# A change to a kernel

A Trainium2 kernel in Tile. Each change is traced through the code before it is run; then its result is given, and at the end why.

## The inputs

From the reference program:

~~~python
kernel_name = 'mk_adj_seq_d2_adj_256_3fcf72'
def setup_inputs(seed: int = 0):
    np.random.seed(seed)
    _w = jnp.asarray
    def _rec_inputs():
        import jax
        import jax.numpy as jnp
        _gk = jax.random.key(seed)
        x = -0.0002928 + 1 * jax.random.normal(jax.random.fold_in(_gk, 1), (16, 1024, 256), jnp.float32)
        _w = (1.0 + jnp.arange(1024, dtype=jnp.float32)) ** -0.5
        _w = _w / _w.mean()
        _pij = jnp.clip(0.0078125 * _w[:, None] * _w[None, :], 0.0, 1.0)
        _a = jax.random.uniform(jax.random.fold_in(_gk, 2), (1024, 1024)) < _pij
        _a = jnp.logical_or(_a, jnp.swapaxes(_a, -1, -2))
        _a = jnp.logical_or(_a, jnp.eye(1024, dtype=bool))
        _af = _a.astype(jnp.float32)
        _af = _af * jax.random.uniform(jax.random.fold_in(_gk, 3), (1024, 1024), jnp.float32, 0.05, 5.41998)
        adj = _af
        return x, adj
    x, adj = _rec_inputs()
    def _L0_gnn_setup():
        import jax, jax.numpy as jnp
        import numpy as np
        B, N, D_IN, D_OUT = (4, 4096, 256, 256)
        key = jax.random.key(seed)
        k1, k2, k3, k4, k5 = jax.random.split(key, 5)
        return {'data': jax.random.normal(k1, (B, N, D_IN), dtype=jnp.float32), 'bias1': jax.random.normal(k2, (N, N), dtype=jnp.float32), 'W1': jax.random.normal(k3, (D_OUT, D_IN), dtype=jnp.float32) * (1.0 / np.sqrt(D_IN)), 'W2': jax.random.normal(k4, (D_OUT,), dtype=jnp.float32) * (1.0 / np.sqrt(D_OUT)), 'b2': jax.random.normal(k5, (1,), dtype=jnp.float32) * 0.01, 'bias2': jnp.zeros((D_OUT,), dtype=jnp.float32)}
    _L0_gnn_all = _L0_gnn_setup()
    _L0_gnn_in = {k: v for k, v in _L0_gnn_all.items() if k in ('W1', 'W2', 'b2', 'bias2', )}
    del _L0_gnn_all
    def _L1_gnn_setup():
        import jax, jax.numpy as jnp
        import numpy as np
        B, C, D = (16, 128, 256)
        key = jax.random.key(seed)
        ks = jax.random.split(key, 12)
        s = 0.05
        return {'h_t': jax.random.normal(ks[0], (B, C, D), jnp.float32), 'A_a': jax.random.normal(ks[1], (C, C), jnp.float32) * s, 'A_m': jax.random.normal(ks[2], (C, C), jnp.float32) * s, 'W1': jax.random.normal(ks[3], (2 * D, D), jnp.float32) * s, 'b1': jax.random.normal(ks[4], (D,), jnp.float32) * s, 'W2': jax.random.normal(ks[5], (D, 1), jnp.float32) * s, 'b2': jax.random.normal(ks[6], (1,), jnp.float32) * s, 'Wa': jax.random.normal(ks[7], (D, D), jnp.float32) * s, 'ba': jax.random.normal(ks[8], (D,), jnp.float32) * s, 'Wm': jax.random.normal(ks[9], (D, D), jnp.float32) * s, 'bm': jax.random.normal(ks[10], (D,), jnp.float32) * s, 'beta1': jnp.float32(1.0), 'beta2': jnp.float32(1.0), 'beta3': jnp.float32(1.0)}
    _L1_gnn_all = _L1_gnn_setup()
    _L1_gnn_in = {k: v for k, v in _L1_gnn_all.items() if k in ('W1', 'b1', 'W2', 'b2', 'Wa', 'ba', 'Wm', 'bm', 'beta1', 'beta2', 'beta3', )}
    del _L1_gnn_all
    return {
        "x": x,
        "adj": adj,
        "L0_gnn_W1": _L0_gnn_in["W1"],
        "L0_gnn_W2": _L0_gnn_in["W2"],
        "L0_gnn_b2": _L0_gnn_in["b2"],
        "L0_gnn_bias2": _L0_gnn_in["bias2"],
        "L1_gnn_W1": _L1_gnn_in["W1"],
        "L1_gnn_b1": _L1_gnn_in["b1"],
        "L1_gnn_W2": _L1_gnn_in["W2"],
        "L1_gnn_b2": _L1_gnn_in["b2"],
        "L1_gnn_Wa": _L1_gnn_in["Wa"],
        "L1_gnn_ba": _L1_gnn_in["ba"],
        "L1_gnn_Wm": _L1_gnn_in["Wm"],
        "L1_gnn_bm": _L1_gnn_in["bm"],
        "L1_gnn_beta1": _L1_gnn_in["beta1"],
        "L1_gnn_beta2": _L1_gnn_in["beta2"],
        "L1_gnn_beta3": _L1_gnn_in["beta3"],
    }
~~~

## The kernel

This version passes the check below. Parts that the changes do not touch are left out, as marked.

~~~python
from contextlib import ExitStack
import concourse.bass as bass
import concourse.tile as tile
from concourse import mybir
from concourse.masks import make_identity
from concourse._compat import with_exitstack
F32 = mybir.dt.float32
AF = mybir.ActivationFunctionType
ALU = mybir.AluOpType
AX = mybir.AxisListType
PSUM = bass.MemoryType.PSUM
P = 128
BANK = 512
GRP = 32
SLOPE = 0.01
NEG = -1.0
BIG = 3.0e38
SPAN = 5000.0
GV = 8
G = 4
W = 8
WIDTHS = (8,) * 13 + (7, 6, 5, 4, 3, 3, 2, 1)
TILES = len(WIDTHS)
SLOTS = [(t, s) for t, width in enumerate(WIDTHS) for s in range(width)]
# ... lines 25 to 30 stand in the diff
def dense_layers(
    ctx: ExitStack,
    tc: tile.TileContext,
    x: bass.AP,
    adj: bass.AP,
    g0_W1: bass.AP,
    g0_W2: bass.AP,
    g0_b2: bass.AP,
    g0_bias2: bass.AP,
    g1_W1: bass.AP,
# ... lines 41 to 51 left out
):
    nc = tc.nc
    B, N, D = x.shape
    C = N // P
    H = D // P
    V = N // BANK
    const = ctx.enter_context(tc.tile_pool(name="const", bufs=1))
    xpool = ctx.enter_context(tc.tile_pool(name="xpool", bufs=1))
    ppool = ctx.enter_context(tc.tile_pool(name="ppool", bufs=4, space=PSUM))
    ident = const.tile([P, P], F32, name="ident")
    make_identity(nc, ident)
    ones = const.tile([P, P], F32, name="ones")
# ... lines 64 to 67 left out
    w1_in = const.tile([P, H, D], F32, name="w1_in")
    nc.sync.dma_start(out=w1_in, in_=g0_W1.rearrange("(h p) i -> p h i", p=P))
    nc.scalar.dma_start(out=x_sb, in_=x_view[0])
    def rows(src, name):
        t = const.tile([P, src.shape[0]], F32, name=name)
        nc.gpsimd.dma_start(out=t, in_=src.partition_broadcast(P))
        return t
    w2_bc = rows(g0_W2, "w2_bc")
    b2_0 = rows(g0_b2, "b2_0")
    bias2_bc = rows(g0_bias2, "bias2_bc")
    adj_sb = const.tile([P, C, N], F32, name="adj_sb")
# ... lines 79 to 81 left out
    wuv = const.tile([P, 2 * H, D], F32, name="wuv")
    nc.sync.dma_start(out=wuv, in_=g1_W1.rearrange("(h p) k -> p h k", p=P))
    wa = const.tile([P, H, D], F32, name="wa")
    nc.sync.dma_start(out=wa, in_=g1_Wa.rearrange("(h p) e -> p h e", p=P))
    wm = const.tile([P, H, D], F32, name="wm")
    nc.sync.dma_start(out=wm, in_=g1_Wm.rearrange("(h p) e -> p h e", p=P))
    b1_col = const.tile([P, H, 1], F32, name="b1_col")
    nc.gpsimd.dma_start(out=b1_col, in_=g1_b1.rearrange("(h p o) -> p h o", p=P, o=1))
    band = const.tile([P, H, 2 * GRP - 1], F32, name="band")
    nc.gpsimd.memset(band, 0.0)
    w2_col = const.tile([P, H, 1], F32, name="w2_col")
    nc.gpsimd.dma_start(out=w2_col, in_=g1_W2.rearrange("(h p) o -> p h o", p=P))
    nc.gpsimd.tensor_copy(band[:, :, GRP - 1 : GRP], w2_col)
    b2_1 = rows(g1_b2, "b2_1")
    be1 = rows(beta1, "be1")
    be2 = rows(beta2, "be2")
    be3 = rows(beta3, "be3")
    bz = rows(g1_ba, "ba_bc")
    bm_bc = rows(g1_bm, "bm_bc")
    nc.vector.tensor_scalar(bm_bc, bm_bc, be3, None, ALU.mult)
    nc.vector.scalar_tensor_tensor(bz, bz, be2, bm_bc, ALU.mult, ALU.add)
    nc.vector.tensor_scalar(wa, wa, be2, None, ALU.mult)
    nc.vector.tensor_scalar(wm, wm, be3, None, ALU.mult)
    w1T = const.tile([P, H, D], F32, name="w1T")
    for i in range(H):
# ... lines 107 to 109 left out
        nc.vector.tensor_copy(w1T[:, i, :], pt[:, :D])
    work = ctx.enter_context(tc.tile_pool(name="work", bufs=1))
    soft = ctx.enter_context(tc.tile_pool(name="soft", bufs=2))
    hid = ctx.enter_context(tc.tile_pool(name="hid", bufs=8))
    spool = ctx.enter_context(tc.tile_pool(name="spool", bufs=2, space=PSUM))
# ... lines 115 to 119 left out
    def transposed(src, name, tag):
        t = work.tile([P, H, N], F32, name=name, tag=tag)
# ... lines 122 to 133 left out
    def batch(b, following):
        xT = transposed(x_sb, "xT", "t0")
        xb = work.tile([P, C, D], F32, name="xb", tag="t1")
        for c in range(C):
            nc.gpsimd.tensor_add(xb[:, c, :], x_sb[:, c, :], bias2_bc)
        if following is not None:
            nc.sync.dma_start(out=x_sb, in_=x_view[following])
        feats = work.tile([P, C, D], F32, name="feats", tag="t2")
        f1 = work.tile([P, C], F32, name="f1")
        for c in range(C):
            pf = ppool.tile([P, BANK], F32, tag="ps", name="pf")
            for h in range(H):
                nc.tensor.matmul(
                    pf[:, :D],
                    lhsT=xT[:, h, c * P : (c + 1) * P],
                    rhs=w1T[:, h, :],
# ... lines 150 to 158 left out
        frow = work.tile([P, N], F32, name="frow")
# ... lines 160 to 169 left out
        hn = work.tile([P, C, D], F32, name="hn")
        for c in range(C):
            e = soft.tile([P, N], F32, name="e")
# ... lines 173 to 198 left out
        hT = transposed(hn, "hT", "t0")
        pu = work.tile([P, H, N], F32, name="pu")
        pw = work.tile([P, H, N], F32, name="pw")
        for k in range(H):
            for g in range(V):
                for which in range(2):
                    pp = ppool.tile([P, BANK], F32, tag="ps", name="pp")
                    for h in range(H):
                        nc.tensor.matmul(
                            pp,
                            lhsT=wuv[:, which * H + h, k * P : (k + 1) * P],
                            rhs=hT[:, h, g * BANK : (g + 1) * BANK],
# ... lines 211 to 218 left out
        mT = work.tile([P, H, N], F32, name="mT")
        for h in range(H):
            for g in range(V):
# ... lines 222 to 231 left out
                nc.vector.tensor_tensor(mT[:, h, cols], pm, hT[:, h, cols], ALU.mult)
        sa = work.tile([P, C, N], F32, name="sa")
        for c in range(C):
            ps = spool.tile([P, V, BANK], F32, name="ps_s")
            for r in range(GRP):
                for k in range(H):
                    hs = []
                    for j in range(P // GRP):
                        u = c * P + j * GRP + r
                        hd = hid.tile([P, N], F32, name="hd")
# ... lines 242 to 247 left out
                        hs.append(hd)
# ... lines 249 to 261 left out
        aT = work.tile([P, H, N], F32, name="aT", tag="t1")
# ... lines 263 to 275 left out
        z = work.tile([P, C, D], F32, name="z", tag="t2")
        for c in range(C):
# ... lines 278 to 280 left out
            for t, w in ((mT, wm), (aT, wa)):
# ... lines 282 to 296 left out
class Timetable:
    def __init__(self):
        self.entries = []
        self.now = 0.0
    def at(self, time, emit):
        self.entries.append((time, len(self.entries), emit))
    def matmuls(self, columns, emit):
        self.at(self.now, emit)
        self.now += columns * 4 / 2400
        return self.now
# ... lines 307 to 310 left out
def edge_layers(
    ctx: ExitStack,
# ... lines 313 to 318 left out
    g0_bias2: bass.AP,
# ... lines 320 to 332 left out
):
    nc = tc.nc
    B, N, D = x.shape
    C = N // P
    H = D // P
    NG = B // G
    I32 = mybir.dt.int32
    const = ctx.enter_context(tc.tile_pool(name="const", bufs=1))
    dram = ctx.enter_context(tc.tile_pool(name="dram", bufs=1, space=bass.MemoryType.DRAM))
    p1 = ctx.enter_context(tc.tile_pool(name="p1", bufs=4, space=PSUM))
    p2 = ctx.enter_context(tc.tile_pool(name="p2", bufs=2, space=PSUM))
    ctx.enter_context(tc.manual_schedule())
    ident = const.tile([P, P], F32, name="ident")
    make_identity(nc, ident)
    adj_sb = const.tile([P, C, N], F32, name="adj_sb")
# ... lines 348 to 353 stand in the diff
    list_stack = ExitStack()
    keep = list_stack.enter_context(tc.tile_pool(name="lists", bufs=1, side="right"))
    keys = list_stack.enter_context(tc.tile_pool(name="keys", bufs=2, side="right"))
    held = {}
    def load_x(b):
        held[b] = xs.tile([P, C, D], F32, name="xh")
        nc.sync.dma_start(out=held[b], in_=x_view[b])
    w1_in = keep.tile([P, H, D], F32, name="w1_in")
    nc.sync.dma_start(out=w1_in, in_=g0_W1.rearrange("(h p) i -> p h i", p=P))
    def rows(src, name, pool=const):
        t = pool.tile([P, src.shape[0]], F32, name=name)
        nc.scalar.dma_start(out=t, in_=src.partition_broadcast(P))
        return t
    b2_0 = rows(g0_b2, "b2_0")
    load_x(0)
    for c in range(C):
        nc.sync.dma_start(out=adj_sb[:, c, :], in_=adj_view[:, c, :])
    w2_col0 = const.tile([P, H, 1], F32, name="w2_col0")
    nc.scalar.dma_start(out=w2_col0, in_=g0_W2.rearrange("(h p o) -> p h o", p=P, o=1))
    w2_k = keep.tile([P, H], F32, name="w2_k")
    nc.scalar.dma_start(out=w2_k, in_=g1_W2.rearrange("(h p) o -> p (h o)", p=P))
    b1_k = keep.tile([P, H], F32, name="b1_k")
    nc.scalar.dma_start(out=b1_k, in_=g1_b1.rearrange("(h p) -> p h", p=P))
    uv_in = keep.tile([P, 2, H, D], F32, name="uv_in")
    for i in range(2):
        nc.scalar.dma_start(
# ... lines 380 to 390 stand in the diff
    be3 = rows(beta3, "be3")
    bz = rows(g1_ba, "ba_bc")
    bm_bc = rows(g1_bm, "bm_bc", keep)
    nc.vector.tensor_scalar(bm_bc, bm_bc, be3, None, ALU.mult)
    nc.vector.scalar_tensor_tensor(bz, bz, be2, bm_bc, ALU.mult, ALU.add)
    nc.vector.tensor_scalar(wa, wa, be2, 0.5, ALU.mult, ALU.mult)
    nc.vector.tensor_scalar(wm, wm, be3, None, ALU.mult)
    b2_h = const.tile([P, 1], F32, name="b2_h")
    nc.vector.tensor_scalar(b2_h, b2_1, 0.5, None, ALU.mult)
    b2_s = const.tile([P, 1], F32, name="b2_s")
    nc.vector.tensor_scalar(b2_s, b2_0, SLOPE, None, ALU.mult)
    w2_rep = keep.tile([P, H, P], F32, name="w2_rep")
# ... lines 403 to 410 stand in the diff
            nc.tensor.transpose(pt[:, o * P : (o + 1) * P], w1_in[:, o, i * P : (i + 1) * P], ident)
        nc.vector.tensor_copy(w1T[:, i, :D], pt[:, :D])
        pw = p1.tile([P, BANK], F32, tag="p1", name="pw")
        for o in range(H):
            nc.tensor.matmul(
                pw[:, :P],
                lhsT=w1_in[:, o, i * P : (i + 1) * P],
                rhs=w2_rep[:, o, :],
                start=(o == 0),
                stop=(o == H - 1),
            )
        nc.vector.tensor_copy(wrow[:, i, :], pw[:, :P])
        nc.vector.tensor_copy(w1T[:, i, D : D + 1], pw[:, :1])
    upper = const.tile([P, P], F32, name="upper")
    nc.gpsimd.memset(upper, 1.0)
    nc.gpsimd.affine_select(
        out=upper,
        in_=upper,
        pattern=[[1, P]],
        compare_op=ALU.is_gt,
        fill=0.0,
        base=0,
        channel_multiplier=-1,
    )
# ... lines 435 to 442 stand in the diff
            number, [[P, H]], base=0, channel_multiplier=1, allow_small_or_imprecise_dtypes=True
        )
        across = keep.tile([P, R], F32, name="across")
        nc.gpsimd.iota(
            across, [[1, R]], base=0, channel_multiplier=0, allow_small_or_imprecise_dtypes=True
        )
        up = keep.tile([P, H], F32, name="up")
        nc.vector.tensor_scalar(up, w2_k, 0.0, None, ALU.is_ge)
        ps = p1.tile([P, BANK], F32, tag="p1", name="ps")
# ... lines 452 to 468 left out
        to_place = keep.tile([P, 2, H, R], F32, name="to_place")
# ... lines 470 to 484 left out
        for i in range(2):
# ... lines 486 to 495 left out
            for h in range(H):
                pw = p1.tile([P, BANK], F32, tag="p1", name="pw")
                for k in range(H):
                    nc.tensor.matmul(
                        pw[:, :R],
# ... lines 501 to 505 left out
                nc.scalar.copy(wuv[:, i, h, :], pw[:, :R])
        pw = p1.tile([P, BANK], F32, tag="p1", name="pw")
        for k in range(H):
            nc.tensor.matmul(
                pw[:, :R],
                lhsT=b1_rep[:, k, :],
                rhs=to_place[:, 0, k, :],
                start=(k == 0),
                stop=(k == H - 1),
            )
        nc.vector.tensor_copy(bu, pw[:, :R])
        nc.vector.memset(bu[:, HALF - 1 : HALF], -BIG)
    table_d = dram.tile([TILES * P, W + 1], F32, name="table_d")
    sa_d = [dram.tile([N * N, G], F32, name=f"sa_d{i}") for i in range(NG)]
# ... lines 520 to 531 stand in the diff
    f_least = const.tile([P, C], F32, name="f_least")
    nc.vector.memset(f_least, BIG)
    def edges():
        lists = 1 + C
        most = max(ROUNDS)
        skip = float(1 << 20)
        rev = keep.tile([P, N], F32, name="rev")
        hub = keep.tile([P, N // SEGS], F32, name="hub")
        rev_h = keep.tile([P, N // SEGS], F32, name="rev_h")
        count = keep.tile([P, lists], F32, name="count")
# ... lines 542 to 546 left out
        at = keep.tile([P, lists, most], I32, name="at")
        recs = [keep.tile([P, r, W + 1], F32, name=f"rec{n}") for n, r in enumerate(ROUNDS)]
        def prepare():
            nc.sync.dma_start(
                out=table_d.rearrange("(p t) f -> p (t f)", p=P), in_=zero[:, : TILES * (W + 1)]
            )
            for q in range(SEGS):
                part = slice(q * HUB, (q + 1) * HUB)
                nc.gpsimd.iota(
                    rev_h[part],
                    [[-P, C], [-1, HUB]],
                    base=N - HUB * q,
# ... lines 559 to 565 left out
            for to, pattern, first in (
                (rev, [[-1, N]], N),
# ... lines 568 to 570 left out
            ):
                nc.gpsimd.iota(
                    to,
                    pattern,
                    base=first,
# ... lines 576 to 581 left out
            for n, rounds in enumerate(ROUNDS):
# ... lines 583 to 592 left out
        def counted(n):
            seen = keys.tile([P, N], F32, name="key", tag="key")
# ... lines 595 to 606 left out
        def placed():
# ... lines 608 to 613 left out
            pieces = keep.tile([P, W, lists], F32, name="pieces")
            full = pieces[:, 0, :]
# ... lines 616 to 618 left out
            nc.vector.tensor_tensor(
                pieces[:, 1:, :],
# ... lines 621 to 625 left out
            flat = pieces.rearrange("p k l -> p (k l)")
# ... lines 627 to 644 left out
            nc.vector.tensor_tensor(short, begin[:, 1:, :], pieces[:, 1:, :], ALU.mult)
# ... lines 646 to 648 left out
            some = keep.tile([P, lists], F32, name="some")
# ... lines 650 to 675 left out
        def keyed(n):
            key = keys.tile([P, N], F32, name="key", tag="key")
            if n == 0:
                key = key[:, : N // SEGS]
# ... lines 680 to 687 left out
        def listed(n, r):
# ... lines 689 to 702 left out
            tc.declare_no_dep(dma.ins, group="table", reason="rows of their own")
            tc.add_to_no_dep_group("table", dma.ins)
        tab = keep.tile([P, TILES, W + 1], F32, name="tab")
        def decode():
# ... lines 707 to 710 left out
            nc.vector.tensor_scalar(v, key, -1.0, float(N), ALU.mult, ALU.add)
            nc.vector.tensor_scalar(v, v, float(N - 1), None, ALU.min)
            nc.vector.tensor_copy(idx_v, v)
            flat = keep.tile([P, TILES, W], F32, name="flat")
            nc.vector.scalar_tensor_tensor(
                flat,
                tab[:, :, W].unsqueeze(2).to_broadcast([P, TILES, W]),
                float(N),
# ... lines 719 to 722 left out
            none = keep.tile([P, TILES, W], F32, name="none")
            nc.vector.tensor_scalar(none, key, 0.0, float(2 * N * N), ALU.is_equal, ALU.mult)
            nc.vector.tensor_tensor(flat, flat, none, ALU.add)
            nc.vector.tensor_copy(idx_s, flat)
        prepare()
        sorted_columns()
        for n in range(lists):
            times.at(36.0 + 1.2 * n, lambda n=n: counted(n))
        times.at(50.0, placed)
        time = 66.0
# ... lines 733 to 742 stand in the diff
        for q in range(C):
            nc.tensor.transpose(
                pt[:, q * P : (q + 1) * P], held[b][:, q, h * P : (h + 1) * P], ident
            )
    def keep_turned(b, h):
        if h == 0:
            st["xT"] = work.tile([P, H, N], F32, name="xT")
            nc.scalar.copy(st["xT"][:, h, :], st.pop(("turn", b, h)))
        else:
            nc.vector.tensor_copy(st["xT"][:, h, :], st.pop(("turn", b, h)))
    def add_bias(b):
        nc.vector.tensor_tensor(
            held[b], held[b], bias2_bc.unsqueeze(1).to_broadcast([P, C, D]), ALU.add
        )
    def rows_of_f(b):
        pr = st["pr"] = p2.tile([P, 2 * BANK], F32, tag="p2", name="pr")
        for k in range(2):
            for h in range(H):
                nc.tensor.matmul(
                    pr[:, k * BANK : (k + 1) * BANK],
                    lhsT=wrow[:, h, :],
# ... lines 764 to 767 left out
    def keep_f(b):
        frow = st["frow"] = work.tile([P, N], F32, name="frow")
        nc.scalar.activation(frow, st.pop("pr"), AF.Identity, bias=b2_0)
        gb = st["gb"] = work.tile([P, 1], F32, name="gb")
        nc.vector.tensor_reduce(gb, frow, AX.X, ALU.max)
        nc.vector.tensor_scalar(gb, gb, -SLOPE, b2_s, ALU.mult, ALU.add)
    def features(b, c2):
        pf = st["pf", c2] = p2.tile([P, 2, BANK], F32, tag="p2", name="pf")
        for i in range(2):
            c = 2 * c2 + i
            for h in range(H):
                nc.tensor.matmul(
                    pf[:, i, : D + 1],
                    lhsT=st["xT"][:, h, c * P : (c + 1) * P],
                    rhs=w1T[:, h, :],
# ... lines 783 to 785 left out
    def keep_features(b, c2):
        if c2 == 0:
            st["feats", b] = two.tile([P, C, D + 1], F32, name="feats")
            st["f99"] = work.tile([P, C], F32, name="f99")
# ... lines 790 to 792 left out
        )
        nc.scalar.activation(
            feats[:, 2 * c2 : 2 * c2 + 2, D], pf[:, :, D], AF.Exp, bias=st["gb"], scale=SLOPE
        )
        for i in range(2):
            c = 2 * c2 + i
            nc.scalar.activation(
                feats[:, c, :D], pf[:, i, :D], AF.Copy, scale=feats[:, c, D : D + 1]
            )
        if c2 == C // 2 - 1:
# ... lines 803 to 809 stand in the diff
    def add_adj(b, c):
        e = st["e", b, c]
        top = st["top", b, c] = two.tile([P, 1], F32, name="top")
        nc.vector.tensor_tensor_reduce(
            e, e, adj_sb[:, c, :], -1.0, BIG, ALU.add, ALU.min, accum_out=top
        )
    def exponentials(b, c):
        e = st["e", b, c]
        nc.scalar.activation(e, e, AF.Exp, bias=st.pop(("top", b, c)), scale=-1.0)
    def turn_e(b, c):
# ... lines 820 to 823 left out
    def keep_eT(b, c):
        eT = st["eT", b, c] = two.tile([P, C, P], F32, name="eT")
# ... lines 826 to 837 left out
    def keep_h(b, c):
        pv = st.pop(("pv", b, c))
        inv = two.tile([P, 1], F32, name="inv")
        nc.vector.reciprocal(inv, pv[:, D : D + 1])
        hn = held[b][:, c, :]
        nc.vector.scalar_tensor_tensor(hn, pv[:, :D], inv, hn, ALU.mult, ALU.add)
    def turn_h(b, i):
        ph = st["ph"] = p1.tile([P, H, 2 * P], F32, tag="p1", name="ph")
        for h in range(H):
            for k in range(2):
                nc.tensor.transpose(
                    ph[:, h, k * P : (k + 1) * P],
                    held[b][:, 2 * i + k, h * P : (h + 1) * P],
                    ident,
                )
    def keep_hT(b, i):
        half, at = divmod(2 * i * P, BANK)
        if at == 0:
            st["hT", b, half] = work.tile([P, H, BANK], F32, name=f"hT{half}")
        st["hTi", b, i] = st["hT", b, half][:, :, at : at + 2 * P]
        nc.scalar.copy(st["hTi", b, i], st.pop("ph"))
    def end(b, i, side, k):
        pp = st["pp", side, k] = p1.tile([P, BANK], F32, tag="p1", name=f"pp{side}")
        for h in range(H):
            nc.tensor.matmul(
                pp[:, :R],
                lhsT=st["hTi", b, i][:, h, k * P : (k + 1) * P],
                rhs=wuv[:, side, h, :],
# ... lines 866 to 868 left out
    def keep_end(b, i, side, k):
        if k == 0:
            st["end", side] = two.tile([P, 2, R], F32, name=f"end{side}")
        e, pp = st["end", side], st.pop(("pp", side, k))
        if side == 0:
            nc.vector.tensor_tensor(e[:, k, :], pp[:, :R], bu, ALU.add)
        else:
            nc.scalar.copy(e[:, k, :], pp[:, :R])
        if k == 1:
            g, j = divmod(b, G)
            rows = slice(2 * i * P, (2 * i + 2) * P)
            nc.sync.dma_start(
                out=(pu_d, pw_d)[side][g][rows, j * R : (j + 1) * R].rearrange(
# ... lines 882 to 885 left out
    def weighed(b, i):
        pp = st["pea"] = p1.tile([P, 2, D], F32, tag="p1", name="pea")
        for k in range(2):
            for h in range(H):
                nc.tensor.matmul(
                    pp[:, k, :],
                    lhsT=st["hTi", b, i][:, h, k * P : (k + 1) * P],
                    rhs=wa[:, h, :],
                    start=(h == 0),
                    stop=(h == H - 1),
                )
    def keep_weighed(b, i):
        g, j = divmod(b, G)
        e = two.tile([P, 2, D], F32, name="ea")
        nc.scalar.copy(e, st.pop("pea"))
        nc.sync.dma_start(
            out=ha_d[g][2 * i * P : (2 * i + 2) * P, j * D : (j + 1) * D].rearrange(
                "(c p) k -> p c k", p=P
# ... lines 904 to 909 stand in the diff
        for c in range(C):
            nc.tensor.matmul(
                pm,
                lhsT=held[b][:, c, h * P : (h + 1) * P],
                rhs=adj_sb[:, c, span],
                start=(c == 0),
                stop=(c == C - 1),
# ... lines 917 to 923 stand in the diff
    def product(b, i):
        pz = st["pz", i] = p1.tile([P, 2, D], F32, tag="p1", name="pz")
        for k in range(2):
            at = (2 * i + k) * P % BANK
            for h in range(H):
                nc.tensor.matmul(
                    pz[:, k, :],
                    lhsT=st["mT"][:, h, at : at + P],
                    rhs=wm[:, h, :],
                    start=(h == 0),
                    stop=(h == H - 1),
# ... lines 935 to 941 stand in the diff
        nc.sync.dma_start(
            out=zb_d[g][2 * i * P : (2 * i + 2) * P, j * D : (j + 1) * D].rearrange(
                "(c p) k -> p c k", p=P
# ... lines 945 to 953 stand in the diff
        if s == 0:
            gu = st["gu", t] = pools["gath"].tile([P, G * R], F32, name="gu", bufs=4)
            nc.gpsimd.indirect_dma_start(
                out=gu,
                out_offset=None,
                in_=pu_d[g],
                in_offset=bass.IndirectOffsetOnAxis(ap=key_u[:, t : t + 1], axis=0),
            )
        gv = st["gv", k] = pools["gath"].tile([P, G * R], F32, name="gv", bufs=GV)
# ... lines 963 to 968 left out
    def scatter(g, lg, i, k):
        t, s = SLOTS[k]
        dma = nc.gpsimd.indirect_dma_start(
# ... lines 972 to 975 left out
            bounds_check=N * N - 1,
# ... lines 977 to 980 left out
    def by_batch(tile):
        return tile.rearrange("p (g r) -> p g r", r=R)
    def compare(k, half):
        if k in [0, *PARTS] and half == 0:
            st["lg"] = pools["gath"].tile([P, PARTS[0], G], F32, name="lg", bufs=3)
        cols, op = ((slice(0, HALF), ALU.max), (slice(HALF, R), ALU.min))[half]
        mv = by_batch(st["gv", k])[:, :, cols]
        mu = by_batch(st["gu", SLOTS[k][0]])[:, :, cols]
        nc.vector.tensor_tensor(mv, mv, mu, op)
    def place_of(k):
        part = next(i for i, end in enumerate(PARTS) if k < end)
        return (PARTS[part - 1] if part else 0), PARTS[part]
    def sums(k, js, lg):
        one = by_batch(st["gv", k])
        i = k - place_of(k)[0]
        if len(js) == G:
# ... lines 997 to 1007 left out
    def scores(g, start, pace, on_vector):
        for k in range(len(SLOTS)):
            time = start + k * pace
            def first(k=k):
                for n in range(AHEAD) if k == 0 else ():
                    fetch(g, n)
                if k + AHEAD < len(SLOTS):
                    fetch(g, k + AHEAD)
                for _ in range(min(len(late), 2 if len(late) > PARTS[0] - 4 else 1)):
                    late.pop(0)()
            def last(k=k):
                k0, k1 = place_of(k)
                lg = st["lg", k0]
                nc.vector.tensor_scalar(
                    lg[:, : k1 - k0, :], lg[:, : k1 - k0, :], 1.0, None, ALU.add
                )
                late.extend(lambda i=i: scatter(g, lg, i, k0 + i) for i in range(k1 - k0))
            times.at(time - (12.0 if k == 0 else 0.0), first)
            times.at(time + 0.1, lambda k=k: compare(k, 0))
            times.at(time + 0.9, lambda k=k: compare(k, 1))
            k0, k1 = place_of(k)
            if k == k0:
                times.at(time + 0.2, lambda k0=k0: st.update({("lg", k0): st["lg"]}))
            summed = lambda js, k=k, k0=k0: sums(k, js, st["lg", k0])
            if on_vector(k):
                times.at(time + 1.7, lambda f=summed: f(range(G)))
            else:
                times.at(time + 2.3, lambda f=summed: f((0, 1)))
                times.at(time + 3.8, lambda f=summed: f((2, 3)))
            if k + 1 == k1:
                times.at(time + 4.6, lambda k=k, k0=k0: gates(k, st["lg", k0]))
                times.at(time + 5.2, last)
# ... lines 1040 to 1052 stand in the diff
            in_=sa_d[g].rearrange("(c p v) g -> p c (v g)", p=P, v=N)[
                :, c0 : c0 + C // 2, vc * P * G : (vc + 1) * P * G
            ],
        )
    def weigh_sa(g, vc, half):
        c0 = half * C // 2
        sat = st["sat", g, vc, half]
        a = adj_sb[:, c0 : c0 + C // 2, vc * P : (vc + 1) * P]
        nc.vector.tensor_tensor(
            sat, sat, a.unsqueeze(3).to_broadcast([P, C // 2, P, G]), ALU.mult
        )
# ... lines 1064 to 1082 stand in the diff
        )
    def add_bz(g, vc):
        zg = st["zg", g, vc]
        nc.vector.tensor_tensor(zg, zg, bz.unsqueeze(1).to_broadcast([P, G, D]), ALU.add)
    def store_z(g, vc):
        zg = st.pop(("zg", g, vc))
        nc.vector.tensor_tensor(zg, zg, st["pzg", g, vc], ALU.add)
        nc.sync.dma_start(
            out=out[g * G : (g + 1) * G, vc * P : (vc + 1) * P, :].rearrange("b p k -> p b k"),
            in_=zg,
        )
    def clear(g, k):
        flat = sa_d[g].rearrange("n g -> (n g)").rearrange("(k p z) -> k p z", p=P, z=1024)
        nc.sync.dma_start(out=flat[k], in_=zero)
    pieces = N * N * G // (P * 1024)
# ... lines 1098 to 1108 left out
    def before(b, c, time):
        times.at(time, lambda: logits(b, c))
        times.at(time + 1.4, lambda: add_adj(b, c))
        times.at(time + 4.5, lambda: exponentials(b, c))
# ... lines 1113 to 1121 left out
    def both_ends(b, i):
        for side in range(2):
            for k in range(2):
                time = times.matmuls(2 * R, lambda side=side, k=k: end(b, i, side, k))
                times.at(time + 0.3, lambda side=side, k=k: keep_end(b, i, side, k))
        time = times.matmuls(4 * D, lambda: weighed(b, i))
        times.at(time + 0.3, lambda: keep_weighed(b, i))
    def messages(b, half, h):
        time = times.matmuls(C * BANK, lambda: message(b, half, h))
        times.at(time + 0.3, lambda: keep_message(b, half, h))
    def products(b, *ids):
        for i in ids:
            time = times.matmuls(4 * D, lambda i=i: product(b, i))
            times.at(time + 0.3, lambda i=i: keep_product(b, i))
        return time + 1.0
    times = Timetable()
    made = edges()
    times.now = 14.0
    begin(0)
    times.at(times.now + 3.0, lambda: add_bias(0))
    times.now += 2.0
# ... lines 1143 to 1191 stand in the diff
        both_ends(b, 1)
        transposes(b, 7)
        if b + 1 < B:
            begin(b + 1)
            times.at(times.now + 3.0, lambda b=b: add_bias(b + 1))
        turned_ends(b, 2)
        attention(b, 6)
        both_ends(b, 2)
        if b + 1 < B:
            begin_f(b + 1)
            begin_features(b + 1, 0)
            before(b + 1, 0, times.now + 1.5)
            begin_features(b + 1, 1)
        attention(b, 7)
# ... lines 1206 to 1211 stand in the diff
    times.now += 1.0
    both_ends(B - 1, 3)
    started.append(times.now + 16.0)
    for half in range(2):
        for h in range(H):
            messages(B - 1, half, h)
        times.now += 1.0
        time = products(B - 1, 2 * half, 2 * half + 1)
# ... lines 1220 to 1226 stand in the diff
        lambda: pools.update(gath=ctx.enter_context(tc.tile_pool(name="gath", bufs=1))),
    )
    for g in range(NG - 1):
        scores(g, started[g], (started[g + 1] - started[g]) / len(SLOTS), lambda k: k % 5 in (1, 3))
    def check():
        ends_f = work.tile([P, 2], F32, name="ends_f")
        nc.vector.tensor_reduce(ends_f[:, 0:1], f_most, AX.X, ALU.max)
        nc.vector.tensor_reduce(ends_f[:, 1:2], f_least, AX.X, ALU.min)
        pe = p1.tile([P, BANK], F32, tag="p1", name="pe")
        for i in range(2):
# ... lines 1237 to 1240 left out
                start=True,
                stop=True,
            )
        wide = work.tile([1, 3], F32, name="wide")
        nc.vector.tensor_reduce(wide[:, 0:1], pe[0:1, :P], AX.X, ALU.max)
        nc.vector.tensor_reduce(wide[:, 1:2], pe[0:1, P : 2 * P], AX.X, ALU.min)
        nc.vector.tensor_tensor(wide[:, 2:3], wide[:, 0:1], wide[:, 1:2], ALU.subtract)
        nc.vector.tensor_scalar(wide[:, 2:3], wide[:, 2:3], SPAN, None, ALU.is_gt)
        far = work.tile([1, 1], I32, name="far")
        nc.vector.tensor_tensor(far, wide[:, 2:3], bad[0:1, :], ALU.max)
# ... lines 1251 to 1285 stand in the diff
    nc = tc.nc
    I32 = mybir.dt.int32
    hold = ctx.enter_context(tc.tile_pool(name="hold", bufs=1))
    flag = hold.tile([1, 1], I32, name="flag")
    edge_layers(tc, *args, flag)
    over = nc.values_load(
        flag[0:1, 0:1],
        min_val=0,
        max_val=1,
        skip_runtime_bounds_check_because="it is a comparison's result",
# ... lines 1296 to 1317 left out
def kernel(**inputs):
# ... lines 1319 to 1325 left out
    for name in _INS:
        a = _np.ascontiguousarray(inputs[name])
        arrays[f"in_{name}_dram"] = a
        args.append(nc.dram_tensor(f"in_{name}_dram", a.shape, _mybir.dt.from_np(a.dtype), kind="ExternalInput").ap())
    shape = arrays["in_x_dram"].shape
    args.append(nc.dram_tensor("out_0_dram", shape, _mybir.dt.float32, kind="ExternalOutput").ap())
# ... lines 1332 to 1335 left out
~~~

## The check

Each version is built for the chip and then run in the instruction-level simulator with its race detector on. The run must end, and the outputs must be finite and agree with the reference within bounds. A version can fail by a data race, a semaphore race, a deadlock, NaN or inf, wrong values, a read of memory that it has not written, or a refusal by the build. The simulator fills memory that was never written with NaN and refuses most reads of bytes that still belong to an earlier tile. Tile gives a tile its slot at its first write; tiles of one tag take their slots in the order in which the code first writes them, while other ready work may be reordered; a deadlock over slots is found when the kernel is built. The race detector takes semaphore waits and drains, with what follows from them, as order. Queue order serves between TensorE's matmuls and transposes, except in the row-tile case below; on another engine it does not order a compute instruction's write after an earlier compute instruction's read, whatever the distance. It also counts as data races, when nothing orders them, two engines on one PSUM bank and 32-partition quadrant, reads included; two matmuls from different row tiles of one tiling mode into one bank and quadrant; and two Pool instructions in which different Q7 cores both read or both write the same 16 partitions, the cores being counted from each operand's start partition. A wait on an engine's compute instruction covers its earlier compute instructions. Most reads of SBUF or PSUM bytes last written under another tensor's name are refused, padding included.

## Change 1, to the kernel above

~~~diff
--- before.py
+++ after.py
@@ -25,6 +25,7 @@
 HUB = 32
 SEGS = P // HUB
 ROUNDS = (11, 10, 6, 5, 4, 4, 4, 4, 4)
+LATER = (0, 1, 2, 3)
 HALF = 136
 R = 2 * HALF
 @with_exitstack
@@ -348,6 +349,7 @@
     adj_view = adj.rearrange("(c p) n -> p c n", p=P)
     x_view = x.rearrange("b (c p) d -> b p c d", p=P)
     first_stack = ExitStack()
+    first = first_stack.enter_context(tc.tile_pool(name="first", bufs=1, side="right"))
     xs = first_stack.enter_context(tc.tile_pool(name="xs", bufs=2, side="right"))
     work = first_stack.enter_context(tc.tile_pool(name="work", bufs=1, side="right"))
     two = first_stack.enter_context(tc.tile_pool(name="two", bufs=2, side="right"))
@@ -380,11 +382,11 @@
             out=uv_in[:, i],
             in_=g1_W1[i * D : (i + 1) * D].rearrange("(h p) k -> p h k", p=P),
         )
-    wa = const.tile([P, H, D], F32, name="wa")
+    wa = first.tile([P, H, D], F32, name="wa")
     nc.scalar.dma_start(out=wa, in_=g1_Wa.rearrange("(h p) e -> p h e", p=P))
     wm = const.tile([P, H, D], F32, name="wm")
     nc.scalar.dma_start(out=wm, in_=g1_Wm.rearrange("(h p) e -> p h e", p=P))
-    bias2_bc = rows(g0_bias2, "bias2_bc")
+    bias2_bc = rows(g0_bias2, "bias2_bc", first)
     b2_1 = rows(g1_b2, "b2_1")
     be1 = rows(beta1, "be1")
     be2 = rows(beta2, "be2")
@@ -403,8 +405,8 @@
     nc.vector.memset(w2_rep, 1.0)
     for o in range(H):
         nc.vector.tensor_scalar(w2_rep[:, o, :], w2_rep[:, o, :], w2_col0[:, o, :], None, ALU.mult)
-    w1T = const.tile([P, H, D + 1], F32, name="w1T")
-    wrow = const.tile([P, H, P], F32, name="wrow")
+    w1T = first.tile([P, H, D + 1], F32, name="w1T")
+    wrow = first.tile([P, H, P], F32, name="wrow")
     for i in range(H):
         pt = p1.tile([P, BANK], F32, tag="p1", name="pt")
         for o in range(H):
@@ -435,8 +437,8 @@
     ones = const.tile([P, P], F32, name="ones")
     nc.gpsimd.memset(ones, 1.0)
     many = const.tile([P, 2], F32, name="many")
-    wuv = const.tile([P, 2, H, R], F32, name="wuv")
-    bu = const.tile([P, R], F32, name="bu")
+    wuv = first.tile([P, 2, H, R], F32, name="wuv")
+    bu = first.tile([P, R], F32, name="bu")
     def sorted_columns():
         number = keep.tile([P, H], F32, name="number")
         nc.gpsimd.iota(
@@ -520,12 +522,14 @@
     pu_d = [dram.tile([N, G * R], F32, name=f"pu_d{g}") for g in range(NG)]
     pw_d = [dram.tile([N, G * R], F32, name=f"pw_d{g}") for g in range(NG)]
     ha_d = [dram.tile([N, G * D], F32, name=f"ha_d{g}") for g in range(NG)]
+    h_d = {b: dram.tile([P, C * D], F32, name=f"h_d{b}") for b in LATER}
+    hT_d = {b: dram.tile([P, H * N], F32, name=f"hT_d{b}") for b in LATER}
     zb_d = [dram.tile([N, G * D], F32, name=f"zb_d{g}") for g in range(NG)]
     key_u = const.tile([P, TILES], I32, name="key_u")
     idx_v = const.tile([P, TILES, W], I32, name="idx_v")
     idx_s = const.tile([P, TILES, W], I32, name="idx_s")
     bad = const.tile([P, 1], I32, name="bad")
-    zero = const.tile([P, 1024], F32, name="zero")
+    zero = first.tile([P, 1024], F32, name="zero")
     nc.gpsimd.memset(zero, 0.0)
     f_most = const.tile([P, C], F32, name="f_most")
     nc.vector.memset(f_most, -BIG)
@@ -733,10 +737,11 @@
         for n in range(lists):
             times.at(time, lambda n=n: keyed(n))
             for r in range(ROUNDS[n]):
-                time += 5.5
+                time += 4.4
                 times.at(time, lambda n=n, r=r: listed(n, r))
         times.at(time + 5.0, decode)
         return time + 6.0
+    pools = {"dense": work}
     st = {}
     def turn(b, h):
         pt = st["turn", b, h] = p2.tile([P, 2 * BANK], F32, tag="p2", name="pt2")
@@ -803,7 +808,7 @@
             nc.vector.tensor_tensor(f_most, f_most, f99, ALU.max)
             nc.vector.tensor_tensor(f_least, f_least, f99, ALU.min)
     def logits(b, c):
-        e = st["e", b, c] = two.tile([P, N], F32, name="e")
+        e = st["e", b, c] = two.tile([P, N], F32, name="e", bufs=3)
         nc.scalar.activation(
             e, st["frow"], AF.Relu, bias=st["f99"][:, c : c + 1], scale=1.0 - SLOPE
         )
@@ -904,6 +909,28 @@
             ),
             in_=e,
         )
+    def put_off(b):
+        nc.sync.dma_start(out=h_d[b], in_=held[b].rearrange("p c d -> p (c d)"))
+        for half in range(2):
+            nc.sync.dma_start(
+                out=hT_d[b].rearrange("p (h n) -> p h n", h=H)[
+                    :, :, half * BANK : (half + 1) * BANK
+                ],
+                in_=st["hT", b, half],
+            )
+    def take_up(b):
+        held[b] = pools["late"].tile([P, C, D], F32, name="h_again", bufs=1)
+        nc.sync.dma_start(out=held[b].rearrange("p c d -> p (c d)"), in_=h_d[b])
+        for half in range(2):
+            st["hT", b, half] = pools["late"].tile(
+                [P, H, BANK], F32, name=f"hT_again{half}", bufs=1
+            )
+            nc.sync.dma_start(
+                out=st["hT", b, half],
+                in_=hT_d[b].rearrange("p (h n) -> p h n", h=H)[
+                    :, :, half * BANK : (half + 1) * BANK
+                ],
+            )
     def message(b, half, h):
         span = slice(half * BANK, (half + 1) * BANK)
         pm = st["pm", h] = p1.tile([P, BANK], F32, tag="p1", name="pm")
@@ -917,7 +944,7 @@
             )
     def keep_message(b, half, h):
         if h == 0:
-            st["mT"] = work.tile([P, H, BANK], F32, name="mT")
+            st["mT"] = pools["dense"].tile([P, H, BANK], F32, name="mT", bufs=1)
         nc.vector.tensor_tensor(
             st["mT"][:, h, :], st.pop(("pm", h)), st["hT", b, half][:, h, :], ALU.mult
         )
@@ -935,7 +962,7 @@
                 )
     def keep_product(b, i):
         g, j = divmod(b, G)
-        zb = two.tile([P, 2, D], F32, name="zb")
+        zb = pools["dense"].tile([P, 2, D], F32, name="zb", bufs=2)
         nc.vector.scalar_tensor_tensor(
             zb, held[b][:, 2 * i : 2 * i + 2, :], be1, st.pop(("pz", i)), ALU.mult, ALU.add
         )
@@ -945,9 +972,9 @@
             ),
             in_=zb,
         )
-    pools = {}
     PARTS = [16, 32, 48, 64, 80, 96, 112, 124, 131, len(SLOTS)]
     AHEAD = 6
+    SA = 4
     late = []
     def fetch(g, k):
         t, s = SLOTS[k]
@@ -1040,13 +1067,16 @@
         ended = start + len(SLOTS) * pace + 4.0
         times.at(ended, lambda: [late.pop(0)() for _ in range(len(late))])
         return ended
-    def load_ha(g):
-        st["ha", g] = pools["late"].tile([P, C, G * D], F32, name="ha_g")
-        nc.sync.dma_start(out=st["ha", g], in_=ha_d[g].rearrange("(c p) k -> p c k", p=P))
+    def load_ha(g, half):
+        c0 = half * C // 2
+        ha = st["ha", g, half] = pools["late"].tile([P, C // 2, G * D], F32, name="ha_g", bufs=3)
+        nc.sync.dma_start(
+            out=ha, in_=ha_d[g].rearrange("(c p) k -> p c k", p=P)[:, c0 : c0 + C // 2, :]
+        )
     def load_sa(g, vc, half):
         c0 = half * C // 2
         sat = st["sat", g, vc, half] = pools["late"].tile(
-            [P, C // 2, P, G], F32, name="sat", bufs=3
+            [P, C // 2, P, G], F32, name="sat", bufs=SA
         )
         nc.sync.dma_start(
             out=sat.rearrange("p c v g -> p c (v g)"),
@@ -1064,19 +1094,18 @@
     def gather(g, vc, half):
         if half == 0:
             st["pzg"] = p2.tile([P, G, D], F32, tag="p2", name="pzg")
-        c0 = half * C // 2
         sat = st.pop(("sat", g, vc, half))
         for j in range(G):
             for c in range(C // 2):
                 nc.tensor.matmul(
                     st["pzg"][:, j, :],
                     lhsT=sat[:, c, :, j],
-                    rhs=st["ha", g][:, c0 + c, j * D : (j + 1) * D],
+                    rhs=st["ha", g, half][:, c, j * D : (j + 1) * D],
                     start=(half == 0 and j % 2 == 0 and c == 0),
                     stop=(half == 1 and j % 2 == 1 and c == C // 2 - 1),
                 )
     def load_zb(g, vc):
-        st["zg", g, vc] = pools["late"].tile([P, G, D], F32, name="zg")
+        st["zg", g, vc] = pools["late"].tile([P, G, D], F32, name="zg", bufs=3)
         nc.sync.dma_start(
             out=st["zg", g, vc].rearrange("p g k -> p (g k)"),
             in_=zb_d[g][vc * P : (vc + 1) * P, :],
@@ -1143,49 +1172,51 @@
     begin_f(0)
     for c2 in range(C // 2):
         begin_features(0, c2)
-    before(0, 0, times.now)
-    before(0, 1, times.now + 3.0)
+    for c in range(3):
+        before(0, c, times.now + 3.0 * c)
     times.now += 8.0
     started = []
     for b in range(B):
+        dense = b > 0 and b - 1 not in LATER
         if b:
             turned_ends(b - 1, 3)
         transposes(b, 0)
         if b:
             both_ends(b - 1, 3)
+            if b - 1 in LATER:
+                times.at(times.now, lambda b=b: put_off(b - 1))
             if b % G == 0:
                 started.append(times.now + 16.0)
-        before(b, 2, times.now)
+        before(b, 3, times.now)
         transposes(b, 1)
-        if b:
+        if dense:
             messages(b - 1, 0, 0)
         attention(b, 0)
-        before(b, 3, times.now)
+        before(b, 4, times.now)
         transposes(b, 2)
-        if b:
+        if dense:
             messages(b - 1, 0, 1)
         attention(b, 1)
-        before(b, 4, times.now)
+        before(b, 5, times.now)
         transposes(b, 3)
-        if b:
+        if dense:
             products(b - 1, 0, 1)
         attention(b, 2)
-        if b:
+        if dense:
             messages(b - 1, 1, 0)
-        before(b, 5, times.now)
+        before(b, 6, times.now)
         transposes(b, 4)
-        if b:
+        if dense:
             messages(b - 1, 1, 1)
         attention(b, 3)
-        before(b, 6, times.now)
+        before(b, 7, times.now)
         transposes(b, 5)
-        time = products(b - 1, 2, 3) if b else times.now
+        time = products(b - 1, 2, 3) if dense else times.now
         if b + 1 < B:
             times.at(time, lambda b=b: load_x(b + 1))
         turned_ends(b, 0)
         attention(b, 4)
         both_ends(b, 0)
-        before(b, 7, times.now)
         transposes(b, 6)
         turned_ends(b, 1)
         attention(b, 5)
@@ -1206,6 +1237,7 @@
         if b + 1 < B:
             before(b + 1, 1, times.now + 0.5)
             begin_features(b + 1, 2)
+            before(b + 1, 2, times.now + 2.5)
             begin_features(b + 1, 3)
     times.now += 1.0
     turned_ends(B - 1, 3)
@@ -1220,7 +1252,7 @@
     for g in range(NG):
         for k in range(pieces):
             n = g * pieces + k
-            times.at(45.0 + 370.0 * n / (NG * pieces), lambda g=g, k=k: clear(g, k))
+            times.at(45.0 + 310.0 * n / (NG * pieces), lambda g=g, k=k: clear(g, k))
     times.at(max(made, started[0] - 30.0), list_stack.close)
     times.at(
         max(made, started[0] - 29.0),
@@ -1251,35 +1283,53 @@
         nc.sync.dma_start(out=flag, in_=far)
     def turn_over():
         first_stack.close()
-        pools["late"] = ctx.enter_context(tc.tile_pool(name="late", bufs=2, side="right"))
+        pools["late"] = pools["dense"] = ctx.enter_context(
+            tc.tile_pool(name="late", bufs=2, side="right")
+        )
     times.at(time + 0.5, check)
     times.at(time + 1.0, turn_over)
-    start = started[-1]
-    ended = scores(NG - 1, start, 4.15, lambda k: k % 8 == 7)
-    halves = [(g, vc, half) for g in range(NG) for vc in range(C) for half in range(2)]
+    order = [*range(1, NG - 1), 0, NG - 1]
+    halves = [(g, vc, half) for g in order for vc in range(C) for half in range(2)]
+    last = halves.index((NG - 1, 0, 0))
+    dense = {}
+    for i, b in enumerate(LATER):
+        at = 8 * i
+        dense[at] = lambda b=b: messages(b, 0, 0)
+        dense[at + 1] = lambda b=b: messages(b, 0, 1)
+        dense[at + 2] = lambda b=b: products(b, 0, 1)
+        dense[at + 3] = lambda b=b: messages(b, 1, 0)
+        dense[at + 4] = lambda b=b: messages(b, 1, 1)
+        dense[at + 5] = lambda b=b: products(b, 2, 3)
     lead = time + 2.0
-    n = (NG - 1) * C * 2
-    pace = (ended - lead - 16.0) / n
-    when = [lead + 14.0 + i * pace for i in range(n)] + [
-        ended + 26.0 + i * 7.0 for i in range(len(halves) - n)
-    ]
-    times.at(lead, lambda: load_ha(0))
+    times.now = lead + 14.0
+    when = []
     for i, (g, vc, half) in enumerate(halves):
-        due = lead + 0.1 * i if i < 2 else when[i - 2] + 0.1
+        when.append(times.now)
+        end_of = times.matmuls(2 * C * D, lambda p=(g, vc, half): gather(*p))
+        if half == 0:
+            times.at(when[i] + 0.05, lambda g=g, vc=vc: st.update({("pzg", g, vc): st["pzg"]}))
+        else:
+            times.at(end_of - 3.0, lambda g=g, vc=vc: add_bz(g, vc))
+            times.at(end_of + 0.5, lambda g=g, vc=vc: store_z(g, vc))
+        if i in dense:
+            dense[i]()
+    ended = scores(
+        NG - 1, started[-1], (when[last] - 30.0 - started[-1]) / len(SLOTS), lambda k: k % 8 == 7
+    )
+    for i, b in enumerate(LATER):
+        times.at(lead + 1.0 if i == 0 else when[8 * i - 2] + 2.0, lambda b=b: take_up(b))
+    for n, (g, half) in enumerate((g, half) for g in order for half in range(2)):
+        due = lead + 0.1 * n if n < 3 else when[(n - 3) // 2 * 16 + 14 + (n - 3) % 2] + 0.1
+        times.at(due, lambda g=g, half=half: load_ha(g, half))
+    for i, (g, vc, half) in enumerate(halves):
+        due = lead + 0.15 + 0.1 * i if i < SA else when[i - SA] + 0.1
         if g + 1 == NG:
             due = max(due, ended + 0.1 + 0.01 * i)
         times.at(due, lambda p=(g, vc, half): load_sa(*p))
-        times.at(when[i] - 3.0, lambda p=(g, vc, half): weigh_sa(*p))
-        times.at(when[i], lambda p=(g, vc, half): gather(*p))
+        times.at(when[i] - 5.0, lambda p=(g, vc, half): weigh_sa(*p))
         if half == 0:
-            due = lead + 0.2 * i if i < 4 else when[i - 3] + 7.4
+            due = lead + 0.2 * i + 0.3 if i < 6 else when[i - 4] + 0.2
             times.at(due, lambda g=g, vc=vc: load_zb(g, vc))
-            times.at(due + 4.0, lambda g=g, vc=vc: add_bz(g, vc))
-            if vc == 1 and g + 1 < NG:
-                times.at(when[i] + 0.2, lambda g=g: load_ha(g + 1))
-            times.at(when[i] + 0.05, lambda g=g, vc=vc: st.update({("pzg", g, vc): st["pzg"]}))
-        else:
-            times.at(when[i] + 7.2, lambda g=g, vc=vc: store_z(g, vc))
     times.run()
 @with_exitstack
 def tile_graph_layers(ctx: ExitStack, tc: tile.TileContext, *args):
~~~

### Trace

1. The diff in order:
   - `LATER = (0, 1, 2, 3)` is added.
   - A right-side pool `first` is added. `wa`, `bias2_bc`, `w1T`, `wrow`, `wuv`, `bu` and `zero` move there from `const`.
   - DRAM tiles `h_d` and `hT_d` are added for batches 0 to 3.
   - `listed` calls are spaced 4.4 instead of 5.5.
   - Tag `e` gets 3 buffers.
   - `put_off` and `take_up` spill and reload `held` and `hT`.
   - `mT` and `zb` now come from `pools["dense"]`.
   - `ha_g` is halved with 3 buffers; `sat` gets 4 buffers and `zg` 3.
   - The batch loop defers messages of 0 to 3 and issues `before` earlier. `clear` runs over 310.
   - The tail has a new group order, a new time line and new due times.

2. Does any tile moved to `first` get read after `first_stack.close()`? The close is in `turn_over` at `time + 1.0`. Late work uses `adj_sb`, `wm`, `bz` and `be1`, none of which moves. `wuv`, `bu` and `wa` serve `end`, `keep_end` and `weighed`, which finish with `both_ends(B - 1, 3)`. `zero` serves `prepare` and `clear`, whose last time is below 355. The stack order on the right is first, xs, work, two, then lists and keys, and `list_stack` closes first. Closed.

3. Is `put_off(b - 1)` placed while its bytes are valid? It is added at `times.now` after `both_ends(b - 1, 3)`, so all eight `keep_h` and four `keep_hT` of that batch precede it. `held` reuses its slot at `load_x(b + 1)`, emitted later in trip b. `hT0` is next written by `turned_ends(b, 0)`, also later. For b=1 to 4 `dense` is false, and b=5 resumes with messages(4). Both spill tiles are written whole: C*D = 2048 columns, and two spans of 512 for each h. Closed.

4. Is `take_up` clear of the earlier batch? Tags `h_again`, `hT_again0` and `hT_again1` have one buffer each. For i=1 it runs at `when[6] + 2.0`. Batch 0's final products follow half 5, so their last matmul ends at `when[6]` and `keep_product` runs at `when[6] + 0.3`. The reload comes after every reader. The first message of batch 1 follows half 8, about 18 later. Closed.

5. Does group 0's `zb_d` get written before `load_zb` reads it? `order` is [1, 2, 0, 3], so group 0 starts at half 32. Batch 3's products(0, 1) follow half 26 and are kept by `when[27] + 0.3`. `load_zb(0, 0)` is due at `when[28] + 0.2`. Rows 512 and up come from products after half 29, kept by `when[30] + 0.3`, while vc=4 is half 40 and loads at `when[36] + 0.2`. Closed.

6. `ha_g`, 3 buffers: n=3 is due at `when[14] + 0.1`, and n=0's last reader is gather 14, emitted at `when[14]`. n=4 uses 15, n=5 uses 30, n=6 uses 31, n=7 uses 46; each is the last reader of n-3. `sat`, 4 buffers: load i is at `when[i-4] + 0.1`, just after gather i-4. Both orders hold.

7. `e`, 3 buffers: before(b, 3) follows transposes(b, 0), the reader of the slot it takes. `top` has 2 buffers: in batch 0, c=2 writes it at 7.4 and c=0's exponentials have read theirs at 4.5. Closed.

8. Space after the turn, per partition:
   - `late`: ha_g 49152 + sat 32768 + zg 12288 + h_again 8192 + hT_again 8192 + mT 4096 + zb 4096 = 118784.
   - `gath`: gv 34816 + gu 17408 + lg 768 = 52992.
   - The printed `const` tiles: about 39232, of which adj_sb is 32768.
   - The total is about 211008 against 212992 (208 KiB, the figure the Trainium skill's SBUF page gives as usable). It fits by the printed lines, with little spare; some allocations may be among the omitted lines.

9. `zg`, 3 buffers. Is a slot free, in emission order, when `load_zb` asks? Tile number v belongs to halves i=2v and i+1. Its last accesses are in `store_z`: the vector add and the `nc.sync` store, at `end_of + 0.5` of half i+1. The new load is at `when[i - 4] + 0.2`. The tile whose slot it needs belongs to halves i-6 and i-5, so its store is at `end_of(i-5) + 0.5`. `when[i-4]` equals `end_of(i-5)` plus whatever `dense[i-5]` adds.
   - i=6: dense[1] is messages of 8*512 columns, 4096*4/2400 = 6.83. The load is at end_of(1)+7.03 and the store at end_of(1)+0.5. Good.
   - i=8 and i=10: dense[3] and dense[5] exist. Good.
   - i=12: i-5 = 7. The keys for batch 0 are 0 to 5 and for batch 1 are 8 to 13, so `dense[7]` does not exist. `when[8]` is exactly `end_of(7)`. The load is emitted at end_of(7)+0.2 and `store_z` of halves 6, 7 at end_of(7)+0.5.

10. What holds the slots at that point? Tiles for i=6, 8 and 10 occupy all three, and none of their stores has been emitted. The fourth tile's first write is the load DMA on `nc.sync`. It must wait for the release of the i=6 tile, whose final reader is an `out` DMA also on `nc.sync`, issued behind the load. The program runs under `tc.manual_schedule()`, so the timetable gives the order. A wait at the head of SP's stream holds back the store that would satisfy it: a cycle. The removed code had 2 buffers and placed the load at `when[i - 3] + 7.4`, after `store_z` at `when[i-3] + 7.2`; that 0.2 margin is now inverted by 0.3.

11. Does something else release it? `add_bz` and `store_z` are the only users of `zg`, and the loads for i=6, 8 and 10 have already consumed the buffers. The pattern recurs at i=20, at i=28, and at every later i once dense work has ended, so it does not rest on one rounding.

12. Remaining: `load_sa` for group 3 waits until after `ended`, which is `when[48] - 26`, and its scatters are emitted at `ended`. `pools["dense"]` is rebound to `late` only in `turn_over`, after the last in-loop product. These hold. The forecast is a slot deadlock on tag `zg`, found while the kernel is built. The remaining doubt is whether `manual_schedule` would let the store pass the blocked load.

Verdict before the run: it deadlocks (chance of passing: 17 in 100).

### Result

The version deadlocked.

~~~text
DeadlockException: Deadlock detected!
Tile zg_14633 (needed by I-14634, InstDMACopy from kernel.py::1109) is waiting for a slot of tag 'zg' (without tag= or offset=, a tile's tag is its name) of pool 'late' (bufs=3); all of that tag's slots are held by zg_14205, zg_14363, zg_14518.
Tile gv_15044 (needed by I-15047, InstDMACopy from kernel.py::990) is waiting for a slot of tag 'gv' (without tag= or offset=, a tile's tag is its name) of pool 'gath' (bufs=8); all of that tag's slots are held by gv_14871, gv_14881, gv_14903, gv_14924, gv_14963, gv_14976, gv_14998, gv_15012.
If the tiles on a line above must be live at the same time, raise bufs= for their tag or give some of them another tag.
  line 1382, in kernel: with _tile.TileContext(nc) as tc:
~~~

## Trying a fix

Steps 9 and 10 found this: `zg_14633` asks for a fourth slot at `when[i - 4] + 0.2`, before `store_z` at `end_of + 0.5` frees one. The waiting `gv_15044` likely only follows. A repair can emit each reload after that store.

~~~diff
--- before.py
+++ after.py
@@ -1329,5 +1329,5 @@
         times.at(when[i] - 5.0, lambda p=(g, vc, half): weigh_sa(*p))
         if half == 0:
-            due = lead + 0.2 * i + 0.3 if i < 6 else when[i - 4] + 0.2
+            due = lead + 0.2 * i + 0.3 if i < 6 else when[i - 4] + 0.6
             times.at(due, lambda g=g, vc=vc: load_zb(g, vc))
     times.run()
~~~

From i=6 on, `when[i - 4]` is never earlier than `end_of` of half i-5, so 0.6 places each load at least 0.1 behind the store at 0.5. The load still precedes its `add_bz` by several gathers, and the order after the `zb_d` writes only widens. No space is added. The remaining risk is a fault hidden so far, such as an order among left-out lines. Chance of passing: 84 in 100.

The patched version passed the check.

The pass confirms that emitting the `zg` load behind `store_z` ends the deadlock, and bears out the forecast that no hidden order fails the check; the patched version was not run on a chip. It cures the fault and keeps `bufs=3` and the new timetable, giving up 0.4 of each steady reload's lead. `store_z` at `end_of + 0.1` would likely serve too. The patch leaves `gv` as it was, so the pass also settles that the `gv` line only followed from the `zg` wait.

## Why change 1 failed

Under `tc.manual_schedule()` the timetable fixes each queue's order, so the access that frees a slot must not stand behind the load that takes it on the same queue, nor wait for anything behind that load. Here the store and the load are both on `nc.sync`. The rule comes from the message and the emission order in the code. `when[i - 4]` clears the store by itself only where `dense[i - 5]` adds 6.83 or 3.41. Before the change, the load was timed from the same half as the store and lay 0.2 behind it.

On a chip. The build stops while the instructions are being ordered, so no program exists and nothing reaches a chip.

The trace in hindsight. Steps 9 and 10 decided it: the load at +0.2 against the store at +0.5 once `dense[7]` is absent, with both DMAs on `nc.sync`. Recounted, the 6.83, the 0.3 and the recurrence at 20 and 28 hold; from 36 on it meets every even i.

Step 12 is false in "its scatters are emitted at `ended`": `first` pops up to two from `late` at each slot, and only the remainder is flushed at `ended`.

Steps 3 and 7 rest partly on left-out lines, the definitions of `turned_ends`, `attention` and `transposes`. The result settles step 12's doubt whether the store could pass the blocked load. The patched version's pass settles that the narrow space of step 8 suffices.

To carry over. When load and store times of a slot-limited tag are rewritten under a manual schedule, compare the load's emission time with that of the last access to the tile whose slot it takes. Do it also for trips where optional work between them is absent.
